# A change to a kernel

A Trainium2 kernel in Tile. Each change is traced through the code before it is run; then its result is given, and at the end why.

## The inputs

From the reference program:

~~~python
kernel_name = 'mk_seq_preln_d2_jaxref_r8_b5bab5'
~~~

The reference program's inputs, by name, type and shape:

~~~text
L0_attn_seq: float32 [2, 1024, 128]
L0_attn_ln_g: float32 [128]
L0_attn_ln_b: float32 [128]
L0_attn_in_proj_w: float32 [512, 128]
L0_attn_conv_w: float32 [256, 4]
L0_attn_conv_b: float32 [256]
L0_attn_x_proj_w: float32 [40, 256]
L0_attn_dt_proj_w: float32 [256, 8]
L0_attn_dt_proj_b: float32 [256]
L0_attn_A_log: float32 [256, 16]
L0_attn_D: float32 [256]
L0_attn_out_proj_w: float32 [128, 256]
L0_attn_res_scale: float32 []
L0_ffn_gate_W: float32 [128, 8]
L0_ffn_gate_b: float32 [8]
L0_ffn_W1: float32 [8, 128, 256]
L0_ffn_b1: float32 [8, 256]
L0_ffn_W2: float32 [8, 256, 128]
L0_ffn_b2: float32 [8, 128]
L0_ffn_ln_gamma: float32 [128]
L0_ffn_ln_beta: float32 [128]
L1_attn_Wq: float32 [6, 128, 128]
L1_attn_Wk: float32 [6, 128, 128]
L1_attn_bq: float32 [6, 128]
L1_attn_bk: float32 [6, 128]
L1_attn_ln1_w: float32 [6, 128]
L1_attn_ln1_b: float32 [6, 128]
L1_attn_ln2_w: float32 [6, 128]
L1_attn_ln2_b: float32 [6, 128]
L1_attn_ln3_w: float32 [6, 128]
L1_attn_ln3_b: float32 [6, 128]
L1_attn_W1: float32 [6, 512, 128]
L1_attn_b1: float32 [6, 512]
L1_attn_W2: float32 [6, 128, 512]
L1_attn_b2: float32 [6, 128]
L1_ffn_w_gate: float32 [352, 128]
L1_ffn_w_up: float32 [352, 128]
L1_ffn_w_down: float32 [128, 352]
~~~

## The kernel

This version passes the check below. Parts that the changes do not touch are left out, as marked.

~~~python
from contextlib import ExitStack
import concourse.bass as bass
import concourse.tile as tile
from concourse import mybir
from concourse.masks import make_identity
F32 = mybir.dt.float32
BF16 = mybir.dt.bfloat16
AF = mybir.ActivationFunctionType
ALU = mybir.AluOpType
AX = mybir.AxisListType
PSUM = bass.MemoryType.PSUM
P = 128
EPS = 1e-5
B, L, D = 2, 1024, 128
NT = B * L // P
TB = L // P
NS = 16
DI = 256
DTR = 8
KC = 4
NE, HE = 8, 256
NL, NH, DH, FF = 6, 16, 8, 512
DECAY = 16.0
FI = 352
BLK = 16
class Ctx:
    def __init__(self, tc, const):
        self.tc, self.nc = tc, tc.nc
        nc = self.nc
        self.ident = const.tile([P, P], F32, name="ident")
        make_identity(nc, self.ident)
        self.zero = const.tile([P, 1], F32, name="zero")
        nc.gpsimd.memset(self.zero, 0.0)
    def exp_ln_tables(self):
        self.tc.keep_in_program_order(
            self.nc.scalar.preload_act_table_set("natural_log_exp_and_others")
        )
def norm_stats(c, pool, src, n, who):
    nc = c.nc
    st = pool.tile([P, n, 6], F32, tag="ln_st", name=f"st_{who}")
    mv = pool.tile([P, n, 2], F32, tag="ln_mv", name=f"mv_{who}")
# ... lines 42 to 45 left out
    v = pool.tile([P, n], F32, tag="ln_v", name=f"v_{who}")
    nc.vector.tensor_scalar(v, mv[:, :, 1], EPS, None, ALU.add)
    y = pool.tile([P, n], F32, tag="ln_y", name=f"y_{who}")
    nc.scalar.activation(y, v, AF.Ln, bias=c.zero)
    nc.scalar.activation(y, y, AF.Exp, bias=c.zero, scale=-0.5)
    w = pool.tile([P, n], F32, tag="ln_w", name=f"w_{who}")
# ... lines 52 to 54 left out
    r = pool.tile([P, n], F32, tag="ln_r", name=f"r_{who}")
    nc.vector.tensor_mul(r, y, w)
    return mv, r
def norm(c, pool, dst, src, n, who):
    mv, r = norm_stats(c, pool, src, n, who)
    for t in range(n):
        c.nc.vector.tensor_scalar(
            dst[:, t, :], src[:, t, :], mv[:, t, 0:1], r[:, t : t + 1], ALU.subtract, ALU.mult
        )
def norm_affine(c, pool, dst, src, n, gain, shift, who):
    mv, r = norm_stats(c, pool, src, n, who)
    nc = c.nc
    for t in range(n):
        h = pool.tile([P, D], F32, tag="ln_h", name=f"h_{who}_{t}")
        nc.vector.scalar_tensor_tensor(
            h, src[:, t, :], mv[:, t, 0:1], gain, ALU.subtract, ALU.mult
        )
        nc.vector.scalar_tensor_tensor(
            dst[:, t, :], h, r[:, t : t + 1], shift, ALU.mult, ALU.add
        )
def transposed(c, psum, dst, src, n, who):
    nc = c.nc
    for q in range(0, n, 4):
        m = min(4, n - q)
        ps = psum.tile([P, 512], F32, tag="ps", name=f"tp_{who}_{q}")
        for t in range(m):
            nc.tensor.transpose(ps[:, t * P : (t + 1) * P], src[:, q + t, :], c.ident)
        nc.scalar.copy(dst[:, q * P : (q + m) * P], ps[:, : m * P])
def mamba(c, x, w):
    nc, tc = c.nc, c.tc
    NCT = DI // P
    with ExitStack() as ctx:
        wp = ctx.enter_context(tc.tile_pool(name="a_w", bufs=1))
        small = ctx.enter_context(tc.tile_pool(name="a_small", bufs=2))
        big = ctx.enter_context(tc.tile_pool(name="a_big", bufs=1))
        loop = ctx.enter_context(tc.tile_pool(name="a_loop", bufs=2))
        psum = ctx.enter_context(tc.tile_pool(name="a_ps", bufs=3, space=PSUM))
        psa = ctx.enter_context(tc.tile_pool(name="a_psa", bufs=1, space=PSUM))
        dram = ctx.enter_context(tc.tile_pool(name="a_dram", bufs=1, space=bass.MemoryType.DRAM))
        lng = wp.tile([P, 1], F32, name="lng")
        nc.sync.dma_start(lng, w["ln_g"].unsqueeze(1))
        lnb = wp.tile([P, 1], F32, name="lnb")
        nc.sync.dma_start(lnb, w["ln_b"].unsqueeze(1))
        win = wp.tile([P, 4, D], F32, name="win")
        nc.sync.dma_start(win, w["in_proj_w"].rearrange("(c p) d -> p c d", p=P))
        cw = wp.tile([P, NCT, KC], F32, name="cw")
        nc.sync.dma_start(cw, w["conv_w"].rearrange("(c p) k -> p c k", p=P))
        cb = wp.tile([P, NCT, 1], F32, name="cb")
        nc.sync.dma_start(cb, w["conv_b"].rearrange("(c p o) -> p c o", p=P, o=1))
        xpw = wp.tile([DTR + 2 * NS, DI], F32, name="xpw")
        nc.sync.dma_start(xpw, w["x_proj_w"])
        dtw = wp.tile([P, NCT, DTR], F32, name="dtw")
        nc.sync.dma_start(dtw, w["dt_proj_w"].rearrange("(c p) r -> p c r", p=P))
        alog = wp.tile([P, NCT, NS], F32, name="alog")
        nc.sync.dma_start(alog, w["A_log"].rearrange("(c p) s -> p c s", p=P))
        dskip = wp.tile([P, NCT, 1], F32, name="dskip")
        nc.sync.dma_start(dskip, w["D"].rearrange("(c p o) -> p c o", p=P, o=1))
        wout = wp.tile([P, NCT, P], F32, name="wout")
        nc.sync.dma_start(wout, w["out_proj_w"].rearrange("d (c e) -> d c e", e=P))
        rs = wp.tile([P, 1], F32, name="rs")
        nc.sync.dma_start(rs, w["res_scale"].partition_broadcast(P))
        winT = wp.tile([P, 4 * P], F32, name="winT")
        transposed(c, psum, winT, win, 4, "win")
        xpT = wp.tile([P, NCT, DTR + 2 * NS], F32, name="xpT")
        ps = psum.tile([P, 512], F32, tag="ps", name="ps_xpw")
# ... lines 120 to 125 left out
        dtwT = wp.tile([DTR + 1, DI], F32, name="dtwT")
        nc.sync.dma_start(dtwT[DTR : DTR + 1, :], w["dt_proj_b"].unsqueeze(0))
        ps = psum.tile([P, 512], F32, tag="ps", name="ps_dtw")
# ... lines 129 to 133 left out
        woutT = wp.tile([P, NCT * P], F32, name="woutT")
        transposed(c, psum, woutT, wout, NCT, "wout")
        na = wp.tile([P, NCT, NS], F32, name="na")
        nc.scalar.activation(na, alog, AF.Exp, bias=c.zero)
        nc.vector.tensor_scalar(na, na, -1.0, None, ALU.mult)
        s = big.tile([P, NT, D], F32, name="s")
        xnT = [None] * B
        for b in range(B):
            tb = slice(b * TB, (b + 1) * TB)
            norm(c, small, s[:, tb, :], x[:, tb, :], TB, f"a0_{b}")
            xn = big.tile([P, TB, D], F32, tag="xn", name=f"xn_{b}")
            norm(c, small, xn, s[:, tb, :], TB, f"a1_{b}")
            nc.gpsimd.tensor_add(s[:, tb, :], s[:, tb, :], x[:, tb, :])
            xnT[b] = big.tile([P, L], F32, tag="xnT", bufs=2, name=f"xnT_{b}")
            for q in range(0, TB, 4):
                ps = psum.tile([P, 512], F32, tag="ps", name=f"ps_xn_{b}_{q}")
# ... lines 150 to 155 left out
        for b in range(B):
            xp = big.tile([P, NCT, L + KC - 1], F32, tag="xp", name=f"xp_{b}")
            nc.gpsimd.memset(xp[:, :, : KC - 1], 0.0)
            z = big.tile([P, NCT, L], F32, tag="zs", bufs=2, name=f"zs_{b}")
            for k in range(2 * NCT):
                for h in range(L // 512):
                    ps = psum.tile([P, 512], F32, tag="ps", name=f"ps_in_{b}_{k}_{h}")
# ... lines 163 to 178 left out
            xs = big.tile([P, NCT, L], F32, tag="xc", bufs=2, name=f"xc_{b}")
            for k in range(NCT):
                a = loop.tile([P, L], F32, tag="yc", name=f"cv_{b}_{k}")
# ... lines 182 to 191 left out
        one = wp.tile([P, 1], F32, name="one")
        nc.gpsimd.memset(one, 1.0)
        HL = L // 2
        halves = [slice(h * HL, (h + 1) * HL) for h in range(2)]
        dtr = [big.tile([DTR + 1, L], F32, name=f"dtr_{b}") for b in range(B)]
        bcs = [big.tile([2 * NS, L], F32, name=f"bc_{b}") for b in range(B)]
        bcd = [dram.tile([2 * NS, L], F32, name=f"bcd_{b}") for b in range(B)]
        dt = [big.tile([P, NCT, L], F32, name=f"dt_{b}") for b in range(B)]
        dtx = [big.tile([P, NCT, L], F32, name=f"dtx_{b}") for b in range(B)]
        state = big.tile([P, B, NS, NCT], F32, name="state")
        def steps_of(b, h):
# ... lines 203 to 205 left out
            for dst, lo, hi in ((dtr[b], 0, DTR), (bcs[b], DTR, nx)):
                ps = psum.tile([P, 512], F32, tag="ps", name=f"ps_x_{b}_{h}_{lo}")
# ... lines 208 to 219 left out
            for k in range(NCT):
                ps = psum.tile([P, 512], F32, tag="ps", name=f"ps_dt_{b}_{k}_{h}")
# ... lines 222 to 225 left out
                u = loop.tile([P, 512], F32, tag="sp_u", name=f"u_{b}_{k}_{h}")
                nc.scalar.activation(u, ps, AF.Abs, bias=c.zero)
                nc.scalar.activation(u, u, AF.Exp, bias=c.zero, scale=-1.0)
                ww = loop.tile([P, 512], F32, tag="sp_w", name=f"w_{b}_{k}_{h}")
                nc.scalar.activation(ww, u, AF.Identity, bias=one)
                lg = loop.tile([P, 512], F32, tag="sp_l", name=f"l_{b}_{k}_{h}")
# ... lines 232 to 241 left out
                yield
        def onto(ys, k, src, first, last):
            for t in range(4):
                nc.tensor.matmul(
                    ys[k][:, t, :],
                    src[:, t * P : (t + 1) * P],
                    c.ident,
                    is_transpose=True,
                    start=first and t == 0,
                    stop=last,
                    skip_group_check=True,
                )
        def outputs(b, h, ys):
            hs = halves[h]
            yT = loop.tile([P, NCT, 4, P], F32, tag="yT", bufs=1, name=f"yT_{b}_{h}")
# ... lines 257 to 259 left out
            y = loop.tile([P, NCT, HL], F32, tag="y", bufs=1, name=f"y_{b}_{h}")
            for k in range(NCT):
                ps = psum.tile([P, 512], F32, tag="ps", name=f"ps_y_{b}_{h}_{k}")
# ... lines 263 to 267 left out
            ps = psum.tile([P, 512], F32, tag="ps", name=f"ps_o_{b}_{h}")
# ... lines 269 to 288 left out
        for _ in steps_of(0, 0):
# ... lines 290 to 292 left out
        bb, da, db, hh, yc, ys = {}, {}, {}, {}, {}, {}
        def broadcasts(g):
            if g < n:
                b, h, j = todo[g]
                bb[g] = loop.tile([P, 2, HL], F32, tag="bb", bufs=4, name=f"bb_{g}")
                for i in range(2):
                    nc.sync.dma_start(
                        bb[g][:, i, :],
                        bcd[b][i * NS + j, halves[h]].partition_broadcast(P),
                    )
        def decays(g, k):
            if g < n:
                b, h, j = todo[g]
                da[g, k] = psa.tile([P, HL], F32, tag="da", bufs=2, name=f"da_{g}_{k}")
                nc.scalar.activation(
                    da[g, k],
                    dt[b][:, k, halves[h]],
                    AF.Exp,
                    bias=c.zero,
                    scale=na[:, k, j : j + 1],
                )
        def inputs(g):
            if g < n:
                b, h, _ = todo[g]
                for k in range(NCT):
                    db[g, k] = loop.tile([P, HL], F32, tag="db", bufs=4, name=f"db_{g}_{k}")
                    nc.gpsimd.tensor_mul(db[g, k], dtx[b][:, k, halves[h]], bb[g][:, 0, :])
        work = [steps_of(0, 1), steps_of(1, 0), steps_of(1, 1)]
        def advance():
            while work:
                try:
                    next(work[0])
                    return
                except StopIteration:
                    del work[0]
# ... lines 328 to 334 left out
        ):
# ... lines 336 to 340 left out
            for g in range(n + 1):
                broadcasts(g + 3)
                if g < n:
                    b, h, j = todo[g]
                    for k in range(NCT):
                        hh[k] = (psa if k == 0 else loop).tile(
# ... lines 347 to 360 left out
                    yc[g, 0] = loop.tile([P, HL], F32, tag="yc0", name=f"yc_{g}_0")
                    nc.vector.tensor_mul(yc[g, 0], hh[0], bb[g][:, 1, :])
                    inputs(g + 1)
                    yc[g, 1] = loop.tile([P, HL], F32, tag="yc1", name=f"yc_{g}_1")
                    nc.gpsimd.tensor_mul(yc[g, 1], hh[1], bb.pop(g)[:, 1, :])
                if g:
                    b, h, j = todo[g - 1]
                    if j == 0:
                        ys[b, h] = [
                            psa.tile([P, 4, P], F32, tag=f"ys{k}", name=f"ys_{b}_{h}_{k}")
# ... lines 371 to 383 left out
def load_moe(c, wp, w):
    nc = c.nc
    t = {}
    t["w1"] = wp.tile([P, NE, HE], F32, name="m_w1")
    nc.gpsimd.dma_start(t["w1"], w["W1"].rearrange("e d h -> d e h"))
    t["w2"] = wp.tile([P, NE, HE // P, D], F32, name="m_w2")
    nc.gpsimd.dma_start(t["w2"], w["W2"].rearrange("e (c p) d -> p e c d", p=P))
    return t
def moe(c, x, w, t):
    nc, tc = c.nc, c.tc
    NHC = HE // P
    with ExitStack() as ctx:
        wp = ctx.enter_context(tc.tile_pool(name="b_w", bufs=1))
        small = ctx.enter_context(tc.tile_pool(name="b_small", bufs=2))
        big = ctx.enter_context(tc.tile_pool(name="b_big", bufs=1))
        loop = ctx.enter_context(tc.tile_pool(name="b_loop", bufs=3))
        psum = ctx.enter_context(tc.tile_pool(name="b_ps", bufs=2, space=PSUM))
        psh = ctx.enter_context(tc.tile_pool(name="b_psh", bufs=2, space=PSUM))
        pso = ctx.enter_context(tc.tile_pool(name="b_pso", bufs=2, space=PSUM))
        gw = wp.tile([P, NE], F32, name="gw")
        nc.sync.dma_start(gw, w["gate_W"])
        gb = wp.tile([P, NE], F32, name="gb")
        nc.sync.dma_start(gb, w["gate_b"].partition_broadcast(P))
        b1n = wp.tile([NE * NHC, P], F32, name="b1n")
        nc.sync.dma_start(b1n, w["b1"].rearrange("e (c p) -> (e c) p", p=P))
        gam = wp.tile([P, D], F32, name="gam")
        nc.sync.dma_start(gam, w["ln_gamma"].partition_broadcast(P))
        bet = wp.tile([P, D], F32, name="bet")
        nc.sync.dma_start(bet, w["ln_beta"].partition_broadcast(P))
        b2d = wp.tile([P, NT, D], F32, name="b2d")
# ... lines 414 to 416 left out
        b1 = wp.tile([P, NE * NHC], F32, name="b1")
        ps = psum.tile([P, 512], F32, tag="ps", name="ps_b1")
        nc.tensor.transpose(ps[:, : NE * NHC], b1n, c.ident[: NE * NHC, : NE * NHC])
        nc.scalar.copy(b1, ps[:, : NE * NHC])
        first = wp.tile([P, NE, NE], F32, name="first")
# ... lines 422 to 431 left out
        u = big.tile([P, NT, D], F32, name="u")
        for q in range(0, NT, 4):
            norm(c, small, u[:, q : q + 4, :], x[:, q : q + 4, :], 4, f"b0_{q}")
        uT = big.tile([P, NT * P], F32, name="uT")
        transposed(c, psum, uT, u, NT, "u")
        ps = psum.tile([P, 512], F32, tag="ps", name="ps_gate")
# ... lines 438 to 441 left out
        g = big.tile([P, NT, NE], F32, name="g")
# ... lines 443 to 447 left out
        gm = big.tile([P, NT], F32, name="gm")
        nc.vector.tensor_reduce(gm, g, AX.X, ALU.max)
        nc.vector.tensor_sub(g, g, gm.unsqueeze(2).to_broadcast([P, NT, NE]))
        nc.scalar.activation(g, g, AF.Exp, bias=c.zero)
# ... lines 452 to 457 left out
        before = big.tile(shape, F32, name="before")
# ... lines 459 to 464 left out
        more = big.tile(shape, F32, name="more")
        nc.vector.tensor_tensor(more, of_f, of_e, ALU.is_gt)
        nc.vector.tensor_add(before, before, more)
        rank = big.tile([P, NT, NE], F32, name="rank")
        nc.vector.tensor_reduce(rank, before, AX.X, ALU.add)
        hot, val = [], []
        for i in range(2):
            o = big.tile([P, NT, NE], F32, name=f"hot_{i}")
            nc.vector.tensor_scalar(o, rank, float(i), None, ALU.is_equal)
            hv = big.tile([P, NT, NE], F32, name=f"hv_{i}")
            nc.vector.tensor_mul(hv, o, g)
            v = big.tile([P, NT], F32, name=f"val_{i}")
# ... lines 477 to 479 left out
        eo = [big.tile([P, NT, D], F32, name=f"eo_{i}") for i in range(2)]
        inT = [uT, big.tile([P, NT * P], F32, name="boostT")]
        for i in range(2):
            ps = psum.tile([P, 512], F32, tag="ps", name=f"ps_hot_{i}")
            nc.tensor.transpose(ps[:, :P], hot[i].rearrange("p t e -> p (t e)"), c.ident)
            hotT = loop.tile([P, P], F32, tag="hotT", name=f"hotT_{i}")
            nc.scalar.copy(hotT, ps[:, :P])
            for q in range(0, NT, 4):
                ps = psum.tile([P, 512], F32, tag="ps", name=f"ps_b2_{i}_{q}")
# ... lines 489 to 496 left out
            for q in range(0, NT, 4):
                if i == 1:
                    bo = loop.tile([P, 4, D], F32, tag="bo", name=f"bo_{q}")
# ... lines 500 to 503 left out
                for e in range(NE):
                    hT = loop.tile([P, NHC, 512], F32, tag="hT", name=f"hT_{i}_{q}_{e}")
                    ph = psh.tile([P, NHC, 512], F32, tag="ph", name=f"ph_{i}_{q}_{e}")
                    for k in range(NHC):
# ... lines 508 to 514 left out
                        nc.scalar.activation(
                            hT[:, k, :],
                            ph[:, k, :],
                            AF.Relu,
                            bias=b1[:, e * NHC + k : e * NHC + k + 1],
                        )
                    po = pso.tile([P, 4, D], F32, tag="po", name=f"po_{i}_{q}_{e}")
# ... lines 522 to 530 left out
                    for m in range(4):
                        nc.vector.scalar_tensor_tensor(
# ... lines 533 to 535 left out
                            eo[i][:, q + m, :],
                            ALU.mult,
                            ALU.add,
                        )
        for q in range(0, NT, 4):
            for m in range(q, q + 4):
                for i in range(2):
                    nc.vector.scalar_tensor_tensor(
                        u[:, m, :], eo[i][:, m, :], val[i][:, m : m + 1], u[:, m, :],
                        ALU.mult, ALU.add,
                    )
            o = loop.tile([P, 4, D], F32, tag="bo", name=f"fo_{q}")
            norm_affine(c, small, o, u[:, q : q + 4, :], 4, gam, bet, f"b1_{q}")
            nc.gpsimd.tensor_add(x[:, q : q + 4, :], o, x[:, q : q + 4, :])
def load_encoder(c, wp, w):
    nc = c.nc
    t = {}
    for k, n in (("b1", NL * FF // P), ("bq", NL), ("bk", NL)):
        t[k] = wp.tile([n, P], F32, name=f"e_{k}n")
        nc.gpsimd.dma_start(t[k], w[k].rearrange("l (c p) -> (l c) p", p=P))
    return t
LNS = ("ln1_w", "ln1_b", "ln2_w", "ln2_b", "ln3_w", "ln3_b", "b2")
HOLD = "hold"
class Encoder:
    NPART = 3
    ROWS = 9 * DH
    GH = 4
    GT = 4
    LAG = 10
    TH = TB // 2
    HL = L // 2
    def __init__(self, c, ctx, x, w, t):
        self.c, self.nc, self.tc = c, c.nc, c.tc
        self.x, self.w, self.t = x, w, t
        nc, tc = self.nc, self.tc
        pool = lambda name, bufs, **kw: ctx.enter_context(tc.tile_pool(name=name, bufs=bufs, **kw))
        self.wp = pool("c_w", 1)
        self.wl = pool("c_wl", 2)
        self.small = pool("c_small", 3)
        self.act = pool("c_act", 2)
        self.parts = pool("c_parts", 1)
        self.ep = pool("c_e", 13)
        self.kp = pool("c_k", 5)
        self.qp = pool("c_q", 2)
        self.loop = pool("c_loop", 2)
        self.dram = pool("c_dram", 2, space=bass.MemoryType.DRAM)
        self.pss = pool("c_pss", 3, space=PSUM)
        self.psa = pool("c_psa", 1, space=PSUM)
        self.scale = float(DH) ** -0.5
        wp = self.wp
        nrel = 2 * L - P
        self.rel = wp.tile([P, nrel], F32, name="rel")
        nc.gpsimd.iota(
            self.rel,
            pattern=[[-1, nrel]],
            base=L - P,
            channel_multiplier=1,
            allow_small_or_imprecise_dtypes=True,
        )
        nc.scalar.activation(self.rel, self.rel, AF.Abs, bias=c.zero)
        nc.scalar.activation(self.rel, self.rel, AF.Exp, bias=c.zero, scale=-1.0 / DECAY)
        self.cols = {}
        for k in ("b1", "bq", "bk"):
            n = t[k].shape[0]
            src = t[k]
            if k != "b1":
                src = wp.tile([n, DH, NH], F32, name=f"e_{k}o")
                nc.gpsimd.tensor_copy(src, t[k].rearrange("l (h d) -> l d h", d=DH))
                src = src.rearrange("l d h -> l (d h)")
            ps = self.psum(f"ps_e_{k}")
            nc.tensor.transpose(ps[:, :n], src, c.ident[:n, :n])
            self.cols[k] = wp.tile([P, n], F32, name=f"e_{k}")
            nc.scalar.mul(self.cols[k], ps[:, :n], self.scale if k == "bq" else 1.0)
        self.eps = wp.tile([P, 1], F32, name="eps")
        nc.gpsimd.memset(self.eps, EPS)
        self.weights = {}
        self.h = [None] * B
        self.hn = [None] * B
        self.r = [None] * B
        self.qk = [None] * B
    def psum(self, name):
        return self.pss.tile([P, L], F32, tag="sc", name=name)
    def layer(self, l):
        nc, w, wl = self.nc, self.w, self.wl
        raw, t = {}, {}
        raw["wqk"] = wl.tile([P, 2, D], F32, tag="e_Wqk", bufs=1, name=f"e_Wqk_{l}")
        for i, k in enumerate(("Wq", "Wk")):
            nc.sync.dma_start(raw["wqk"][:, i, :], w[k][l])
        raw["w1"] = wl.tile([P, FF // P, D], F32, tag="e_W1", bufs=1, name=f"e_W1_{l}")
        nc.sync.dma_start(raw["w1"], w["W1"][l].rearrange("(c p) i -> p c i", p=P))
        raw["w2"] = wl.tile([P, FF // P, P], F32, tag="e_W2", bufs=1, name=f"e_W2_{l}")
        nc.sync.dma_start(raw["w2"], w["W2"][l].rearrange("o (c p) -> o c p", p=P))
        for k in LNS:
            t[k] = wl.tile([P, D], F32, tag=f"e_{k}", name=f"e_{k}_{l}")
            nc.sync.dma_start(t[k], w[k][l].partition_broadcast(P))
        yield 8
        for k, r in raw.items():
            n = r.shape[1]
            t[k] = wl.tile([P, n * P], F32, tag=f"{k}T", name=f"{k}T_{l}")
            ps = self.psum(f"ps_{k}_{l}")
            for i in range(n):
                nc.tensor.transpose(ps[:, i * P : (i + 1) * P], r[:, i, :], self.c.ident)
            yield HOLD
            if k == "wqk":
                nc.scalar.copy(
                    t[k].rearrange("p (i d h) -> p i h d", i=n, d=DH),
                    ps[:, : n * P].rearrange("p (i h d) -> p i h d", i=n, d=DH),
                )
            else:
                nc.scalar.copy(t[k], ps[:, : n * P])
            yield
        self.weights[l] = t
    def hidden(self, b, who):
        h = self.act.tile([P, TB, D + 1], F32, tag=f"x{b}", name=f"h_{who}")
        self.nc.gpsimd.memset(h[:, :, D : D + 1], 1.0)
        return h
    def transposed(self, src, who):
        n = src.shape[1]
        ps = self.psum(f"tp_{who}")
        for t in range(n):
            self.nc.tensor.transpose(ps[:, t * P : (t + 1) * P], src[:, t, :], self.c.ident)
        yield HOLD
        dst = self.act.tile([P, n * P], F32, tag="hT", name=f"hT_{who}")
        self.nc.scalar.copy(dst, ps[:, : n * P])
        yield
        yield 1
        return dst
    def norm(self, dst, src, who, gain=None, shift=None):
        nc, small, c = self.nc, self.small, self.c
        n = src.shape[1]
        st = small.tile([P, n, 6], F32, tag="ln_st", name=f"st_{who}")
        mv = small.tile([P, n, 2], F32, tag="ln_mv", name=f"mv_{who}")
# ... lines 668 to 676 left out
        y = small.tile([P, n], F32, tag="ln_y", name=f"y_{who}")
        nc.scalar.activation(y, var, AF.Ln, bias=self.eps)
        nc.scalar.activation(y, y, AF.Exp, bias=c.zero, scale=-0.5)
        yield
        yield 1
        r = small.tile([P, n], F32, tag="ln_r", name=f"r_{who}")
        nc.gpsimd.tensor_mul(r, y, y)
        v = small.tile([P, n], F32, tag="ln_v", name=f"v_{who}")
# ... lines 685 to 709 left out
    def project(self, l, b, half):
        nc = self.nc
        who = f"{l}_{b}_{half}"
        while l not in self.weights:
            yield 1
        tl = self.weights[l]
        th, at = self.TH, half * self.HL
        if half == 0:
            dr = [
                self.dram.tile([self.NPART, P, L], BF16, tag=f"d_{k}", name=f"d_{k}_{l}_{b}")
                for k in ("bq", "bk")
            ]
            self.qk[b] = {"who": f"{l}_{b}", "q": dr[0], "k": dr[1], "kt": [], "qt": []}
        qk = self.qk[b]
        hT = yield from self.transposed(self.hn[b][:, th * half : th * half + th, :D], f"h_{who}")
        for i, k in enumerate(("bq", "bk")):
            ps = self.psum(f"ps_{k}_{who}")
            nc.tensor.matmul(
                ps[:, : self.HL], tl["wqk"][:, i * P : (i + 1) * P], hT, start=True, stop=True
            )
            yield HOLD
            o = self.parts.tile([P, self.HL], F32, tag="qk", bufs=2, name=f"{k}_{who}")
            nc.scalar.activation(
                o,
                ps[:, : self.HL],
                AF.Identity,
                bias=self.cols[k][:, l : l + 1],
                scale=self.scale if i == 0 else 1.0,
            )
            yield
            d = (qk["q"], qk["k"])[i]
            for j in range(self.NPART):
                part = self.parts.tile(
                    [P, self.HL], BF16, tag=f"part{j}", name=f"part_{k}_{who}_{j}"
                )
                nc.gpsimd.tensor_copy(part, o)
                if j < self.NPART - 1:
                    nc.gpsimd.tensor_sub(o, o, part)
                nc.sync.dma_start(d[j, :, at : at + self.HL], part)
                yield
        if half == 1:
            self.load_queries(b)
            self.load_keys(b)
            self.load_keys(b)
        yield
    def load_queries(self, b):
        qk = self.qk[b]
        n = len(qk["qt"])
        q = self.qp.tile([self.ROWS, NH, 2 * P], BF16, tag="q", name=f"q_{qk['who']}_{n}")
        for r in range(9):
            self.nc.sync.dma_start(
                q[r * DH : (r + 1) * DH],
                qk["q"][r // 3, :, n * 2 * P : (n + 1) * 2 * P].rearrange(
                    "(d h) t -> d h t", d=DH
                ),
            )
        qk["qt"].append(q)
    def load_keys(self, b):
        qk = self.qk[b]
        g = len(qk["kt"])
        k = self.kp.tile([self.ROWS, self.GH, L], BF16, tag="k", name=f"k_{qk['who']}_{g}")
        n = 3 * DH
        src = qk["k"].rearrange("j (d h) t -> (j d) h t", d=DH)
        for r in range(3):
            self.nc.sync.dma_start(
                k[r * n : (r + 1) * n], src[:, g * self.GH : (g + 1) * self.GH, :]
            )
        qk["kt"].append(k)
    def between(self, l, b, half):
        nc, act = self.nc, self.act
        NF = FF // P
        who = f"{l}_{b}_{half}"
        tl = self.weights[l]
        th, hl = self.TH, self.HL
        hs = slice(half * th, half * th + th)
        r = self.r[b][:, hs, :]
        yield from self.norm(r, r, f"c1_{who}", tl["ln1_w"], tl["ln1_b"])
        yield from self.norm(r, r, f"c2_{who}", tl["ln2_w"], tl["ln2_b"])
        h2T = yield from self.transposed(r, f"h2_{who}")
        h2b = act.tile([P, th, D], F32, tag="h2b", bufs=1, name=f"h2b_{who}")
        nc.gpsimd.tensor_add(h2b, r, tl["b2"].unsqueeze(1).to_broadcast([P, th, D]))
        ff = act.tile([P, NF, hl], F32, tag="ff", bufs=1, name=f"ff_{who}")
        for k in range(NF):
            ps = self.psum(f"ps_f1_{who}_{k}")
            nc.tensor.matmul(
                ps[:, :hl], tl["w1"][:, k * P : (k + 1) * P], h2T, start=True, stop=True
            )
            yield HOLD
            nc.scalar.activation(
                ff[:, k, :],
                ps[:, :hl],
                AF.Relu,
                bias=self.cols["b1"][:, l * NF + k : l * NF + k + 1],
            )
            yield
        for m in range(th):
            ps = self.psum(f"ps_f2_{who}_{m}")
            for k in range(NF):
                nc.tensor.matmul(
                    ps[:, :P],
                    ff[:, k, m * P : (m + 1) * P],
                    tl["w2"][:, k * P : (k + 1) * P],
                    start=k == 0,
                    stop=k == NF - 1,
                )
            yield HOLD
            nc.vector.tensor_add(r[:, m, :], ps[:, :P], h2b[:, m, :])
            yield
        if half == 0:
            self.hn[b] = self.hidden(b, f"{l}_{b}")
        hn = self.hn[b][:, hs, :D]
        yield from self.norm(hn, r, f"c3_{who}", tl["ln3_w"], tl["ln3_b"])
        if l + 1 < NL:
            yield from self.project(l + 1, b, half)
        else:
            at = b * TB + half * th
            nc.gpsimd.tensor_add(self.x[:, at : at + th, :], hn, self.x[:, at : at + th, :])
    def begin(self, i):
        l, b = divmod(i, B)
        who = f"{l}_{b}"
        r = self.act.tile([P, TB, D], F32, tag="r", name=f"r_{who}")
        self.r[b] = r
        self.h[b] = self.hn[b]
        return {"l": l, "b": b, "who": who, "h": self.h[b], "r": r, "qk": self.qk[b]}
    def scores(self, a, s):
        nc = self.nc
        m, hh = divmod(s, NH)
        qk = a["qk"]
        if hh == 0:
            for k in ("nm", "z"):
                a[k, m] = self.small.tile([P, NH], F32, tag=k, name=f"{k}_{a['who']}_{m}")
            if m % 2 == 0 and m + 2 < TB:
                self.load_queries(a["b"])
        if m == 0 and hh % self.GH == 0 and hh // self.GH + 2 < NH // self.GH:
            self.load_keys(a["b"])
        sc = self.psum(f"sc_{a['who']}_{s}")
        q = qk["qt"][m // 2][:, hh, (m % 2) * P : (m % 2 + 1) * P]
        for i in range(L // 512):
            ss = slice(i * 512, (i + 1) * 512)
            nc.tensor.matmul(
                sc[:, ss], q, qk["kt"][hh // self.GH][:, hh % self.GH, ss], start=True, stop=True
            )
        nc.vector.tensor_reduce(a["nm", m][:, hh : hh + 1], sc, AX.X, ALU.max, negate=True)
        a["sc", s] = sc
    def exponentials(self, a, s):
        m, hh = divmod(s, NH)
        e = self.ep.tile([P, L], F32, tag="e", name=f"e_{a['who']}_{s}")
        self.nc.scalar.activation(
            e,
            a.pop(("sc", s)),
            AF.Exp,
            bias=a["nm", m][:, hh : hh + 1],
            accum_out=a["z", m][:, hh : hh + 1],
        )
        a["e", s] = e
    def scaled(self, a, s):
        nc = self.nc
        m, hh = divmod(s, NH)
        rz = self.small.tile([P, self.GT], F32, tag="rz", bufs=4, name=f"rz_{a['who']}_{s}")
        nc.vector.reciprocal(rz, a["z", m][:, hh : hh + self.GT])
        for i in range(self.GT):
            e = a["e", s + i]
            nc.gpsimd.tensor_scalar(e, e, rz[:, i : i + 1], 1.0, ALU.mult, ALU.mult)
    def added(self, a, s, i):
        m, hh = divmod(s, NH)
        if hh == 0 and i == 0:
            a["acc", m] = [
                self.psa.tile([P, 4, P], F32, tag=f"acc{k}", name=f"acc_{a['who']}_{m}_{k}")
                for k in range(2)
            ]
        half, two = divmod(i, 2)
        for j in (2 * two, 2 * two + 1):
            e = a["e", s + j]
            if half:
                del a["e", s + j]
            for n in range(4):
                at = (4 * half + n) * P
                self.nc.tensor.matmul(
                    a["acc", m][half][:, 3 - n, :],
                    e[:, at : at + P],
                    self.c.ident,
                    is_transpose=True,
                    start=hh + j == 0 and n == 0,
                    stop=hh + j == NH - 1,
                    skip_group_check=True,
                )
    def shifted(self, a, m, half):
        t = self.loop.tile([P, self.HL], F32, tag="mean", name=f"mean_{a['who']}_{m}_{half}")
        at = L - P - (4 * half + 3 - m) * P
        self.nc.vector.scalar_tensor_tensor(
            t,
            a["acc", m][half].rearrange("p n q -> p (n q)"),
            1.0 / NH,
            self.rel[:, at : at + self.HL],
            ALU.mult,
            ALU.add,
        )
        a["mean", m, half] = t
    def second(self, a, m, half):
        t = self.loop.tile([P, 4, P], F32, tag="prT", bufs=4, name=f"prT_{a['who']}_{m}_{half}")
        self.nc.scalar.activation(
            t.rearrange("p n q -> p (n q)"),
            a.pop(("mean", m, half)),
            AF.Exp,
            bias=self.c.zero,
        )
        a["prT", m, half] = t
    def mixed(self, a, m):
        prT = [a.pop(("prT", m, half)) for half in range(2)]
        sa = self.psum(f"sa_{a['who']}_{m}")
        for n in range(TB):
            self.nc.tensor.matmul(
                sa[:, : D + 1],
                prT[n // 4][:, 3 - n % 4, :],
                a["h"][:, n, :],
                start=n == 0,
                stop=n == TB - 1,
            )
        a["sa", m] = sa
    def residual(self, a, m):
        nc = self.nc
        sa = a.pop(("sa", m))
        rz2 = self.small.tile([P, 1], F32, tag="rz2", name=f"rz2_{a['who']}_{m}")
        nc.vector.reciprocal(rz2, sa[:, D : D + 1])
        nc.vector.scalar_tensor_tensor(
            a["r"][:, m, :], sa[:, :D], rz2, a["h"][:, m, :D], ALU.mult, ALU.add
        )
    def run(self):
        th = self.TH
        drain(self.layer(0))
        for b in range(B):
            self.hn[b] = self.hidden(b, f"in_{b}")
            for half in range(2):
                hs = slice(half * th, half * th + th)
                src = self.x[:, b * TB : (b + 1) * TB, :][:, hs, :]
                drain(self.norm(self.hn[b][:, hs, :D], src, f"c0_{b}_{half}"))
        for half in range(2):
            drain(self.project(0, 0, half))
        steps = TB * NH
        n = NL * B * steps
        lag, gt = self.LAG, self.GT
        atts = {}
        work = []
        def add(b, pieces):
            work.append([b, pieces, None, 0])
        def advance(i, now):
            try:
                got = next(work[i][1])
            except StopIteration:
                del work[i]
                return False
            work[i][2] = got
            wait = isinstance(got, int)
            work[i][3] = now + got if wait else 0
            return not wait
        def release(now):
            for entry in list(work):
                if entry[2] is HOLD:
                    advance(work.index(entry), now)
        def advance_one(now):
            more = 1 + (now % 4 == 3)
            for entry in list(work):
                if entry[3] <= now and entry in work:
                    more -= advance(work.index(entry), now)
                    if not more:
                        return
        def of(s):
            return atts[s // steps], s % steps
        for half in range(2):
            add(1, self.project(0, 1, half))
        for s in range(n + lag + gt + 6):
            t = s - lag - gt - 5
            if t >= 0 and t % NH == NH - gt:
                a, ts = of(t)
                m = ts // NH
                if m % th == th - 1:
                    add(a["b"], self.between(a["l"], a["b"], m // th))
            if s < n:
                if s % steps == 0:
# ... lines 989 to 991 left out
                    atts[i] = self.begin(i)
                    if i % B == B - 1 and i // B + 1 < NL:
                        work.insert(0, [None, self.layer(i // B + 1), None, 0])
                self.scores(*of(s))
            release(s)
            t = s - lag - gt - 4
            if t >= 0 and t % NH == NH - gt:
                a, ts = of(t)
                self.residual(a, ts // NH)
            if s % gt == 1 and gt < s <= n + 1:
                self.scaled(*of(s - gt - 1))
            t, i = divmod(s - lag, gt)
            t *= gt
            last = 0 <= t < n and t % NH == NH - gt and i % 2
            if 0 <= t < n:
                self.added(*of(t), i)
                if last:
                    a, ts = of(t)
                    self.shifted(a, ts // NH, i // 2)
            if s < n:
                self.exponentials(*of(s))
            if last:
                self.second(a, ts // NH, i // 2)
            t = s - lag - gt - 3
            if t >= 0 and t % NH == NH - gt:
                a, ts = of(t)
                self.mixed(a, ts // NH)
            else:
                advance_one(s)
        while work:
            advance(0, s)
def drain(pieces):
    for _ in pieces:
        pass
def encoder(c, x, w, t):
    with ExitStack() as ctx:
        e = Encoder(c, ctx, x, w, t)
        with c.tc.manual_schedule(
            engines={
                mybir.EngineType.PE,
                mybir.EngineType.DVE,
                mybir.EngineType.Activation,
                mybir.EngineType.Pool,
            }
        ):
            e.run()
def fp4(c, pool, dst, src, n, who):
# ... lines 1039 to 1042 left out
    am = pool.tile([P, n], F32, tag=f"q_am{n}", name=f"am_{who}")[:rows]
    nc.vector.tensor_reduce(
        am, src.rearrange(blocks, k=BLK), AX.X, ALU.max, apply_absolute_value=True
    )
    sc = pool.tile([P, n], F32, tag=f"q_sc{n}", name=f"sc_{who}")[:rows]
    nc.vector.tensor_scalar(sc, am, 1.0 / 6.0, 1e-12, ALU.mult, ALU.max)
    nc.vector.reciprocal(am, sc)
    sg = pool.tile([P, cols], F32, tag=f"q_sg{n}", name=f"sg_{who}")[:rows]
    nc.scalar.activation(sg, src, AF.Sign, bias=c.zero[:rows])
    a = pool.tile([P, cols], F32, tag=f"q_a{n}", name=f"a_{who}")[:rows]
    nc.scalar.activation(a, src, AF.Abs, bias=c.zero[:rows])
    nc.gpsimd.tensor_mul(
        a.rearrange(blocks, k=BLK),
# ... lines 1056 to 1058 left out
    q = pool.tile([P, cols], F32, tag=f"q_q{n}", name=f"q_{who}")[:rows]
    nc.vector.tensor_scalar(q, a, 5.0, 2.0, ALU.is_gt, ALU.mult)
    for mid in (3.5, 2.5):
        nc.vector.scalar_tensor_tensor(q, a, mid, q, ALU.is_gt, ALU.add)
    nc.vector.tensor_scalar(q, q, 2.0, None, ALU.mult)
    for mid in (1.75, 1.25, 0.75, 0.25):
        nc.vector.scalar_tensor_tensor(q, a, mid, q, ALU.is_gt, ALU.add)
# ... lines 1066 to 1071 left out
def load_fp4(c, wp, w):
    nc = c.nc
    t = {}
    for k in ("w_gate", "w_up"):
        t[k] = wp.tile([P, 3, D], F32, name=f"f_{k}")
        nc.gpsimd.dma_start(t[k][:, 0:2, :], w[k][0 : 2 * P, :].rearrange("(c p) d -> p c d", p=P))
        nc.gpsimd.dma_start(t[k][: FI - 2 * P, 2, :], w[k][2 * P : FI, :])
    t["w_down"] = wp.tile([P, FI], F32, name="f_w_down")
    nc.gpsimd.dma_start(t["w_down"], w["w_down"])
    return t
def fp4_ffn(c, x, out, t):
    nc, tc = c.nc, c.tc
    chunks = [(0, P), (P, P), (2 * P, FI - 2 * P)]
    with ExitStack() as ctx:
        wp = ctx.enter_context(tc.tile_pool(name="d_w", bufs=1))
        small = ctx.enter_context(tc.tile_pool(name="d_small", bufs=3))
        loop = ctx.enter_context(tc.tile_pool(name="d_loop", bufs=3))
        psum = ctx.enter_context(tc.tile_pool(name="d_ps", bufs=3, space=PSUM))
        psg = ctx.enter_context(tc.tile_pool(name="d_psg", bufs=2, space=PSUM))
        wT = {}
        for k in ("w_gate", "w_up"):
            wT[k] = wp.tile([P, FI], F32, name=f"f_{k}T")
            ps = psum.tile([P, 512], F32, tag="ps", name=f"ps_{k}")
            for i, (at, m) in enumerate(chunks):
                wq = loop.tile([P, D], F32, tag="wq", name=f"wq_{k}_{i}")
# ... lines 1097 to 1099 left out
        wd = wp.tile([P, FI], F32, name="f_wd")
        fp4(c, small, wd, t["w_down"], FI // BLK, "w_down")
        wdT = wp.tile([P, 3, D], F32, name="f_wdT")
        ps = psum.tile([P, 512], F32, tag="ps", name="ps_wd")
        for i, (at, m) in enumerate(chunks):
            nc.tensor.transpose(ps[:m, i * D : (i + 1) * D], wd[:, at : at + m], c.ident)
            nc.scalar.copy(wdT[:m, i, :], ps[:m, i * D : (i + 1) * D])
        uqT = wp.tile([P, NT * P], F32, name="f_uqT")
        for q in range(0, NT, 4):
            u = loop.tile([P, 4, D], F32, tag="u", name=f"u_{q}")
            norm(c, small, u, x[:, q : q + 4, :], 4, f"d0_{q}")
            uq = loop.tile([P, 4, D], F32, tag="uq", name=f"uq_{q}")
# ... lines 1112 to 1120 left out
        for m in range(NT):
            ut = uqT[:, m * P : (m + 1) * P]
            pg = psg.tile([P, 512], F32, tag="pg", name=f"pg_{m}")
            nc.tensor.matmul(pg[:, :FI], ut, wT["w_gate"], start=True, stop=True)
            pu = psg.tile([P, 512], F32, tag="pu", name=f"pu_{m}")
            nc.tensor.matmul(pu[:, :FI], ut, wT["w_up"], start=True, stop=True)
            hg = loop.tile([P, FI], F32, tag="hg", name=f"hg_{m}")
            nc.scalar.activation(hg, pg[:, :FI], AF.Silu, bias=c.zero)
            nc.vector.tensor_mul(hg, hg, pu[:, :FI])
            hq = loop.tile([P, FI], F32, tag="hq", name=f"hq_{m}")
            fp4(c, small, hq, hg, FI // BLK, f"h_{m}")
            ps = psum.tile([P, 512], F32, tag="ps", name=f"ps_hq_{m}")
            for i, (at, k) in enumerate(chunks):
                nc.tensor.transpose(ps[:k, i * P : (i + 1) * P], hq[:, at : at + k], c.ident)
            hqT = loop.tile([P, 3, P], F32, tag="hqT", name=f"hqT_{m}")
# ... lines 1136 to 1138 left out
            po = psum.tile([P, 512], F32, tag="ps", name=f"po_{m}")
            for i, (at, k) in enumerate(chunks):
                nc.tensor.matmul(po[:, :D], hqT[:k, i, :], wdT[:k, i, :], start=i == 0, stop=i == 2)
            o = loop.tile([P, D], F32, tag="o", name=f"o_{m}")
            nc.vector.tensor_add(o, po[:, :D], x[:, m, :])
            nc.sync.dma_start(out[m * P : (m + 1) * P, :], o)
def part(w, prefix):
    return {k[len(prefix) :]: v for k, v in w.items() if k.startswith(prefix)}
def program(tc, w, out):
    with ExitStack() as ctx:
        const = ctx.enter_context(tc.tile_pool(name="const", bufs=1))
        xs = ctx.enter_context(tc.tile_pool(name="x", bufs=1))
# ... lines 1151 to 1153 left out
        x = xs.tile([P, NT, D], F32, name="x")
        for q in range(0, NT, 4):
            tc.nc.sync.dma_start(x[:, q : q + 4, :], seq[:, q : q + 4, :])
        with tc.tile_pool(name="w_moe", bufs=1) as wp:
# ... lines 1158 to 1160 left out
        with tc.tile_pool(name="w_enc", bufs=1) as wp:
            te = load_encoder(c, wp, part(w, "L1_attn_"))
            encoder(c, x, part(w, "L1_attn_"), te)
        with tc.tile_pool(name="w_fp4", bufs=1) as wp:
            tf = load_fp4(c, wp, part(w, "L1_ffn_"))
            fp4_ffn(c, x, out.rearrange("b l d -> (b l) d"), tf)
_INS = [
# ... lines 1168 to 1176 left out
def kernel(**inputs):
# ... lines 1178 to 1182 left out
    for name in _INS:
        a = np.ascontiguousarray(inputs[name])
        arrays[f"in_{name}"] = a
        w[name] = nc.dram_tensor(
            f"in_{name}", a.shape, mybir.dt.from_np(a.dtype), kind="ExternalInput"
        ).ap()
    out = nc.dram_tensor("out", (B, L, D), F32, kind="ExternalOutput").ap()
# ... lines 1190 to 1194 left out
~~~

## The check

Each version is built for the chip and then run in the instruction-level simulator with its race detector on. The run must end, and the outputs must be finite and agree with the reference within bounds. A version can fail by a data race, a semaphore race, a deadlock, NaN or inf, wrong values, a read of memory that it has not written, or a refusal by the build. The simulator fills memory that was never written with NaN and refuses most reads of bytes that still belong to an earlier tile. Tile gives a tile its slot at its first write; tiles of one tag take their slots in the order in which the code first writes them, while other ready work may be reordered; a deadlock over slots is found when the kernel is built. The race detector takes semaphore waits and drains, with what follows from them, as order. Queue order serves between TensorE's matmuls and transposes, except in the row-tile case below; on another engine it does not order a compute instruction's write after an earlier compute instruction's read, whatever the distance. It also counts as data races, when nothing orders them, two engines on one PSUM bank and 32-partition quadrant, reads included; two matmuls from different row tiles of one tiling mode into one bank and quadrant; and two Pool instructions in which different Q7 cores both read or both write the same 16 partitions, the cores being counted from each operand's start partition. A wait on an engine's compute instruction covers its earlier compute instructions. Most reads of SBUF or PSUM bytes last written under another tensor's name are refused, padding included.

## Change 1, to the kernel above

~~~diff
--- before.py
+++ after.py
@@ -870,7 +870,7 @@
         for i in range(self.GT):
             e = a["e", s + i]
             nc.gpsimd.tensor_scalar(e, e, rz[:, i : i + 1], 1.0, ALU.mult, ALU.mult)
-    def added(self, a, s, i):
+    def added(self, a, s, i, split):
         m, hh = divmod(s, NH)
         if hh == 0 and i == 0:
             a["acc", m] = [
@@ -878,21 +878,27 @@
                 for k in range(2)
             ]
         half, two = divmod(i, 2)
+        H = P // 2
         for j in (2 * two, 2 * two + 1):
             e = a["e", s + j]
             if half:
                 del a["e", s + j]
             for n in range(4):
-                at = (4 * half + n) * P
-                self.nc.tensor.matmul(
-                    a["acc", m][half][:, 3 - n, :],
-                    e[:, at : at + P],
-                    self.c.ident,
-                    is_transpose=True,
-                    start=hh + j == 0 and n == 0,
-                    stop=hh + j == NH - 1,
-                    skip_group_check=True,
-                )
+                if split:
+                    onto = [(half, slice(0, H)), (1 - half, slice(H, P))]
+                else:
+                    onto = [(half, slice(0, P))]
+                for bank, q in onto:
+                    at = (4 * bank + n) * P
+                    self.nc.tensor.matmul(
+                        a["acc", m][bank][:, 3 - n, q],
+                        e[q, at : at + P],
+                        self.c.ident[q, q],
+                        is_transpose=True,
+                        start=hh + j == 0 and n == 0 and (not split or half == 0),
+                        stop=hh + j == NH - 1,
+                        skip_group_check=True,
+                    )
     def shifted(self, a, m, half):
         t = self.loop.tile([P, self.HL], F32, tag="mean", name=f"mean_{a['who']}_{m}_{half}")
         at = L - P - (4 * half + 3 - m) * P
@@ -1002,16 +1008,18 @@
                 self.scaled(*of(s - gt - 1))
             t, i = divmod(s - lag, gt)
             t *= gt
-            last = 0 <= t < n and t % NH == NH - gt and i % 2
+            last = 0 <= t < n and t % NH == NH - gt and i == gt - 1
             if 0 <= t < n:
-                self.added(*of(t), i)
+                self.added(*of(t), i, t // NH < n // NH - 1)
                 if last:
                     a, ts = of(t)
-                    self.shifted(a, ts // NH, i // 2)
+                    for half in range(2):
+                        self.shifted(a, ts // NH, half)
             if s < n:
                 self.exponentials(*of(s))
             if last:
-                self.second(a, ts // NH, i // 2)
+                for half in range(2):
+                    self.second(a, ts // NH, half)
             t = s - lag - gt - 3
             if t >= 0 and t % NH == NH - gt:
                 a, ts = of(t)
~~~

### Trace

1. The diff, hunk by hunk.
   - Hunk 1: `added` gains the argument `split`.
   - Hunk 2: with `split`, each transpose becomes two 64-row matmuls, reading `e[q, at:at+P]` and `ident[q, q]` and writing `acc[bank][:, 3-n, q]`. It touches tags `acc0` and `acc1` and the `start` flag.
   - Hunk 3: `last` moves to `i == 3`; `split` is `t // NH < n // NH - 1`; `shifted` and `second` run for both halves at once. It touches tags `mean` and `prT`.

2. Shapes and operands. The matmul computes `lhsT.T @ rhs`. `e[q, at:at+128]` is [64, 128] and `ident[q, q]` is [64, 64], so the output is [128, 64], which matches `acc[bank][:, 3-n, q]`. Both SBUF operands start at partition 0, or both at 64, and the output starts at PSUM partition 0. The Trainium skill, "TensorE: Matmul & The Clock Gate", requires the tile position to match those start partitions at 0/32/64/96, so these are row tiles (0,0) and (64,0). `ident[64:128, 64:128]` is a diagonal block of the matrix that `make_identity` wrote, hence an identity. All operands are fp32, and each output is 256 contiguous bytes within one bank.

3. Coverage for one group of four heads, j = 0..3:
   - i=0 (half 0, j 0,1): rows 0-63 to acc0 columns 0:64 with key blocks 0-3; rows 64-127 to acc1 columns 64:128 with key blocks 4-7.
   - i=1: the same for j 2,3.
   - i=2 (half 1, j 0,1): rows 0-63 to acc1 columns 0:64; rows 64-127 to acc0 columns 64:128.
   - i=3: the same for j 2,3.
   
   `at = (4 * bank + n) * P` follows `bank`, not `half`. Every (head, key block, query half) is written once, at the place the unsplit version used. `del a["e", s + j]` runs after `e` is bound, at the head's last call, so the lookups at i=0..3 succeed.

4. Does `start` wipe a partial sum? In split mode it is true only at hh=0, j=0, n=0, half=0: once for acc0 and once for acc1. The Trainium skill, "PSUM — Partial Sum Buffer", states that the flag clears the written-bits of the whole bank on the quadrants written, here all four. Later matmuls overwrite where the bit is clear and add where it is set, and an fp32 transpose sets its bits.
   - acc0, j=0: n=0 starts, n=1..3 overwrite columns 0:64 of slots 2, 1, 0; j=1 adds.
   - acc0, i=2, j=0: columns 64:128 still have clear bits and are overwritten; j=1 adds.
   - acc1 mirrors this.
   
   `(not split or half == 0)` prevents a second clear at i=2. `stop` at hh+j=15 fires at i=1 and again at i=3; that flag has no effect on the bits, and `skip_group_check=True` is passed. For the unsplit last tile, half 1 gets its own start on acc1, which no half-0 matmul has touched.

5. When is acc read? Both banks are complete only after i=3 of hh=12. `last` now needs `i == gt - 1`, and both `shifted` calls follow `added` in that step. For m=0: t=12, s=25. All 512 columns of both banks are written by then, so no stale PSUM bytes are read.

6. Slots.
   - `mean` has 2 slots. Both are written at s=25 and read by `second` in the same step; the next pair comes at s=41.
   - `prT` has 4 slots. Two are written at s=25, and `mixed` pops them where s-17=12, at s=29.
   - `acc0` and `acc1` have 1 slot each. The next tile's first write is at s=26, after the two `shifted` reads of s=25 in code order.
   - VectorE at s=25: reduce of `scores(25)`, then two `shifted`, which need only matmuls already issued. ScalarE: `exponentials(25)`, then two `second`.
   
   No wait points forward, so no cycle forms. For the last tile, t=n-4 gives `last` at s=n+9 and `mixed` at n+13, inside `range(n + 20)`. PSUM stays at 3×2 + 2 = 8 banks. Lines 989 to 991 of `run` are left out and are not relied on.

7. Row tiles within one call. Tile (0,0) writes bank `half` and tile (64,0) writes bank `1 - half`. These are two live tiles of 2 KiB each, so two banks. Calls i=0 and i=1 keep the same pairing, as do i=2 and i=3. No bank takes both row tiles inside such a pair.

8. Row tiles across calls. Does one bank see both row tiles unordered? acc0 takes tile (0,0) at s=10 and 11, tile (64,0) at s=12 and 13, and tile (0,0) again at s=14; all four quadrants are written each time. The pairing swaps every two steps. Semaphores do not cover the swap:
   - `scores(12)` waits for an `sc` slot. That slot is freed by readers of matmuls issued before `added` at s=11, or by a held piece.
   - The `e` tiles were scaled on GpSimd at s=5.
   - Only the change of m is covered by a wait, through `shifted` releasing acc.
   
   What does lie between the swapped calls is `self.scores(*of(s))`, issued before `added` in every step with s<n. Its two matmuls contract over `ROWS` = 72 partitions. That exceeds 64 rows, so they span both 64-row tiles and belong to another tiling mode. By the check's rule, queue order serves from the tile-(0,0) write to the scores matmul, and from that matmul to the tile-(64,0) write. The TensorE page cited in step 2 has matmuls starting and ending in program order. The chain closes the pair provided the detector composes those two links; compared directly, the pair fits the description of a row-tile race.

9. Is the separating matmul always present? With n = 6×2×128 = 1536, n//NH - 1 = 95. The last split group is t=1516, running at s=1526..1529, all below 1536, so `scores` precedes each call. Tile 95 runs at s=1530..1545, and from s=1536 no scores are issued. There `split` is false and all its matmuls use 128 rows. Its first write also waits on `shifted` of tile 94. The guard covers every step that lacks a separator.

10. Weighing. Values, flags, slots and space hold on every trip traced. The riskiest new access is the tile-(64,0) write into acc0 at i=2, after the tile-(0,0) writes at i=1. It has no semaphore of its own and is closed by the 72-row matmuls of `self.scores(*of(s))`, with `t // NH < n // NH - 1` switching the split off where they are missing. Should the detector not chain queue order through them, a data race would be met at s=12. The forecast is a pass by a modest margin, with a data race as the main alternative.

Verdict before the run: it passes the check (chance of passing: 57 in 100).

### Result

The version failed with a data race.

~~~text
PsumBankConflict: PSUM bank conflict (core 0): PE WRITE(acc_0_0_0_1_4667) and the earlier PE WRITE(acc_0_0_0_1_4667) both use PSUM bank 7, partitions 0-31, and nothing orders them: the earlier instruction is PE instruction #1489 and engine PE is only synchronized with PE instructions through #1449. PSUM collision: two Tensor Engine matmuls from different row tiles (stationary operands at SBUF partitions 64 and 0, tiling mode 64x128) write the same PSUM bank quadrant (partitions 0-127 and 0-127) without ordering. The PE array runs different row tiles of one tiling mode concurrently; on trn2 this is NRT error 1004 (PSUM_COLLISION) at 4 or more fp32 columns per matmul and silently wrong sums at 1-2 columns.
Prior Instruction I-4705 :  PE Matmult out=[dt.float32@acc_0_0_0_1_4667_set+64:[[512, 128], [1, 64]]] in=[dt.float32@ident_61_set+8256:[[128, 64], [1, 64]], dt.float32@e_0_0_3_4578_set+66432:[[1024, 64], [1, 128]]] start_tensor_calc=False stop_tensor_calc=False is_transpose=True tile_size=(64, 128) tile_position=(64, 0) 
Current Instruction I-4716 :  PE Matmult out=[dt.float32@acc_0_0_0_1_4667_set+384:[[512, 128], [1, 64]]] in=[dt.float32@ident_61_set:[[128, 64], [1, 64]], dt.float32@e_0_0_0_4540_set+512:[[1024, 64], [1, 128]]] start_tensor_calc=False stop_tensor_calc=False is_transpose=True tile_size=(64, 128) tile_position=(0, 0) 
~~~

## Trying a fix

Step 8 found it: I-4705 is tile (64,0) at s=11, I-4716 tile (0,0) at s=12, both in `acc_0_0_0_1`, the mirror of its acc0 pair. PE is synchronized only through #1449, before #1489; the 72-row matmuls supply no order. The repair tried here gives each row tile its own bank.

~~~diff
--- before.py
+++ after.py
@@ -871,9 +871,9 @@
             e = a["e", s + i]
             nc.gpsimd.tensor_scalar(e, e, rz[:, i : i + 1], 1.0, ALU.mult, ALU.mult)
-    def added(self, a, s, i, split):
+    def added(self, a, s, i):
         m, hh = divmod(s, NH)
         if hh == 0 and i == 0:
             a["acc", m] = [
-                self.psa.tile([P, 4, P], F32, tag=f"acc{k}", name=f"acc_{a['who']}_{m}_{k}")
+                self.psa.tile([P, TB, P // 2], F32, tag=f"acc{k}", name=f"acc_{a['who']}_{m}_{k}")
                 for k in range(2)
             ]
@@ -885,27 +885,25 @@
                 del a["e", s + j]
             for n in range(4):
-                if split:
-                    onto = [(half, slice(0, H)), (1 - half, slice(H, P))]
-                else:
-                    onto = [(half, slice(0, P))]
-                for bank, q in onto:
-                    at = (4 * bank + n) * P
+                at = (4 * half + n) * P
+                for bank in range(2):
+                    q = slice(bank * H, (bank + 1) * H)
                     self.nc.tensor.matmul(
-                        a["acc", m][bank][:, 3 - n, q],
+                        a["acc", m][bank][:, TB - 1 - 4 * half - n, :],
                         e[q, at : at + P],
                         self.c.ident[q, q],
                         is_transpose=True,
-                        start=hh + j == 0 and n == 0 and (not split or half == 0),
+                        start=hh + j == 0 and n == 0 and half == 0,
                         stop=hh + j == NH - 1,
                         skip_group_check=True,
                     )
     def shifted(self, a, m, half):
-        t = self.loop.tile([P, self.HL], F32, tag="mean", name=f"mean_{a['who']}_{m}_{half}")
-        at = L - P - (4 * half + 3 - m) * P
+        H = P // 2
+        t = self.loop.tile([P, TB, H], F32, tag="mean", name=f"mean_{a['who']}_{m}_{half}")
+        rel = self.rel[:, m * P : m * P + L].rearrange("p (n q) -> p n q", q=P)
         self.nc.vector.scalar_tensor_tensor(
             t,
-            a["acc", m][half].rearrange("p n q -> p (n q)"),
+            a["acc", m][half],
             1.0 / NH,
-            self.rel[:, at : at + self.HL],
+            rel[:, :, half * H : (half + 1) * H],
             ALU.mult,
             ALU.add,
@@ -913,19 +911,22 @@
         a["mean", m, half] = t
     def second(self, a, m, half):
-        t = self.loop.tile([P, 4, P], F32, tag="prT", bufs=4, name=f"prT_{a['who']}_{m}_{half}")
+        H = P // 2
+        if half == 0:
+            a["prT", m] = self.loop.tile(
+                [P, TB, P], F32, tag="prT", bufs=2, name=f"prT_{a['who']}_{m}"
+            )
         self.nc.scalar.activation(
-            t.rearrange("p n q -> p (n q)"),
+            a["prT", m][:, :, half * H : (half + 1) * H],
             a.pop(("mean", m, half)),
             AF.Exp,
             bias=self.c.zero,
         )
-        a["prT", m, half] = t
     def mixed(self, a, m):
-        prT = [a.pop(("prT", m, half)) for half in range(2)]
+        prT = a.pop(("prT", m))
         sa = self.psum(f"sa_{a['who']}_{m}")
         for n in range(TB):
             self.nc.tensor.matmul(
                 sa[:, : D + 1],
-                prT[n // 4][:, 3 - n % 4, :],
+                prT[:, TB - 1 - n, :],
                 a["h"][:, n, :],
                 start=n == 0,
@@ -1011,5 +1012,5 @@
             last = 0 <= t < n and t % NH == NH - gt and i == gt - 1
             if 0 <= t < n:
-                self.added(*of(t), i, t // NH < n // NH - 1)
+                self.added(*of(t), i)
                 if last:
                     a, ts = of(t)
~~~

Tile (0,0) now writes only acc0 and tile (64,0) only acc1, so no bank sees both. Each bank holds 8 key blocks of 64 queries, 2 KiB, cleared once. The `rel` window ends at 896 + 1024 = 1920, its width, and `prT` keeps 8 KiB per partition. The risk is the new layout through `shifted`, `second` and `mixed`, or a refused strided view; the index arithmetic closes, so a pass is likelier. Chance of passing: 87 in 100.

The patched version passed the check.

The run confirms that with each row tile kept to its own accumulator bank the race is gone and the values agree; the patched version was not run on a chip. The patch cures the fault without an added wait. Separate banks are one repair and not the only one: by the check's rule, a semaphore wait between the two row tiles' writes would also order them. It gives up the unsplit path: `split` is removed, so the last query tile is divided as well. The run tested the new bank layout, the joint `prT` tile and the `rel` window only together.

## Why change 1 failed

The check's rule decides: queue order serves between TensorE's matmuls and transposes, "except in the row-tile case below", so two row tiles of one tiling mode in one bank and quadrant need a wait or an explicit drain. Before the change every transpose into `acc0` and `acc1` contracted over all 128 rows, and queue order sufficed. The Trainium skill, "PSUM — Partial Sum Buffer", agrees that such writes, when they overlap, raise error 1004 at 4 or more fp32 columns per matmul, and give silently wrong sums at 1-2. Whether they overlap on a chip with the `scores` matmuls between them is not settled by a run.

The trace in hindsight. Step 8 found the swap at s=12 and wrote that "compared directly, the pair fits the description of a row-tile race". It then closed the pair with "The chain closes the pair provided the detector composes those two links", and step 10 ranked that condition above the direct reading. The composition was assumed, not checked. The printed check takes "semaphore waits and drains, with what follows from them" as order, withholds queue order across row tiles, and makes no exception for a matmul of another mode in between. Step 8 had itself shown that no semaphore covers the swap, which was enough to forecast the data race. Step 9 only extended the unchecked premise. The deciding steps 3 and 4 hold for the values, and the patched version keeps their rule of one `start` per bank. Step 6's list for VectorE at s=25 leaves out the `reciprocal` of `scaled`, which runs there since 25 % `gt` is 1; it waits only on work already issued, the exponentials and the earlier readers of its `rz` slot, so the conclusion stands.

To carry over. When a change splits matmuls into row tiles, list for each PSUM bank every row tile that writes it across all calls. If a bank gets two row tiles of one tiling mode in the same 32-partition quadrant, look for a semaphore wait or a drain that orders them; other matmuls issued in between do not count as order for this check.
